# A change to a kernel

A Trainium2 kernel in raw Bass. Each change is traced through the code before it is run; then its result is given, and at the end why.

## The inputs

From the reference program:

~~~python
kernel_name = 'mk_adj_preln_d2_adj_r2_5f3689'
~~~

The reference program's inputs, by name, type and shape:

~~~text
x: float32 [4096, 128]
adj: float32 [4096, 4096]
L0_gnn_weight: float32 [128, 128]
L0_gnn_bias: float32 [128]
L1_gnn_context: float32 [4096, 256]
L1_gnn_W_common: float32 [128, 256]
L1_gnn_w_left: float32 [128]
L1_gnn_b_left: float32 []
L1_gnn_w_right: float32 [128]
L1_gnn_b_right: float32 []
~~~

## The kernel

This version passes the check below. Parts that the changes do not touch are left out, as marked.

~~~python
import math
from contextlib import ExitStack
import concourse.bass as bass
from concourse import mybir
F32 = mybir.dt.float32
F16 = mybir.dt.float16
BF16 = mybir.dt.bfloat16
I8 = mybir.dt.int8
I32 = mybir.dt.int32
F8 = mybir.dt.float8e4
ALU = mybir.AluOpType
ACT = mybir.ActivationFunctionType
AX_X = mybir.AxisListType.X
RMAX = bass.bass_isa.ReduceOp.max
P = 128
Q = 32
NQ = P // Q
L = 4
CH = L * P
XSLOTS = 4
HB = 2
HALVES = L // HB
TSLOTS = 4
XT_AHEAD = 4
BESIDE = 8
HIGH_BY_ACT = 5
CLIPPED_BY_POOL = 2
LOW, HIGH = range(NQ // 2), range(NQ // 2, NQ)
MIN_NORM2 = 1e-30
MAX_NORM = 1.0 - 1e-5
ARTANH_RIM = 6.103033822758835
ARTANH_CLIP = 1.0 - 1e-7
LN_EPS = 1e-5
SLOPE = 0.2
SCALE = 4096.0
ONES = 2.0 ** -15 * (1.0 + 0x383838 / 2.0 ** 23)
EDGE_SCALE, EDGE_BIAS = -2.0 ** 60, 2.0 ** -80
class Steps:
    def __init__(self, eng, sem, base=0):
        self.eng, self.sem, self.base, self.n = eng, sem, base, 0
    def __call__(self, ins):
        self.n += 1
        ins.then_inc(self.sem, 1)
        self.eng.wait_ge(self.sem, self.base + self.n)
def bass_two_graph_layers(nc, x, adj, weight, bias, context, w_common, w_left, b_left, w_right, b_right, out):
    N, D = x.shape
    C = context.shape[1]
    NK = N // P
    NC = N // CH
    TH = NC * HALVES
    GW = 2 * D + 2
    assert D == P and NC % 2 == 0 and NC >= 4 and w_common.shape == (P, C)
    with ExitStack() as ctx:
        def sb(name, shape, dt):
            return ctx.enter_context(nc.sbuf_tensor(name, shape, dt))
        def sem(name):
            return ctx.enter_context(nc.semaphore(name))
        mask = sb("mask", [P, NC, NK, CH], I8)
        h2_room = sb("h2_room", [P, NK * D * 4], I8)
        XT_BYTES = NK * D * 4
        SLOTS = 4
# ... lines 62 to 64 left out
        room = sb("room", [P, max(phase_1_bytes, phase_2_bytes) + CH * 4], I8)
# ... lines 66 to 75 left out
        constants = sb("constants", [P, 5], F32)
        def view(tensor, offset, shape, dt):
            size = {F32: 4, F16: 2, I32: 4, I8: 1, F8: 1}[dt]
            n = 1
            for s in shape:
                n *= s
            v = tensor[:, offset:offset + n * size].bitcast(dt)
            if len(shape) == 2:
                v = v.rearrange("p (a b) -> p a b", a=shape[0])
            if len(shape) == 3:
                v = v.rearrange("p (a b c) -> p a b c", a=shape[0], b=shape[1])
            return v
        o = 0
        xt = view(room, o, [NK, D], F32)
        o += NK * D * 4
        loaded = view(room, o, [XSLOTS, L * NQ, L * Q], F32)
        o += XSLOTS * CH * L * 4
        turned = view(room, o, [TSLOTS, CH], F32)
        o = room.shape[1] - CH * 4
        support_T = view(room, o, [CH], F32)
        nl_at = XT_BYTES
        assert (NC - XSLOTS) % XSLOTS == 0
        nl_even = view(room, nl_at, [CH], F32)
        o = nl_at + CH * 4
        G = [None, None]
# ... lines 101 to 104 left out
        def halves_of(dt, shape):
            n = L * CH
            return ([view(room, at * slot_bytes + half * n, shape, dt) for at in range(SLOTS)] for half in (0, 1))
# ... lines 108 to 124 left out
        def tmp(shape):
            n = 4
            for d in shape:
                n *= d
            place[0] -= n
            assert place[0] >= NK * CH
            return view(scratch, place[0], shape, F32)
        cx = tmp([NK, C])
        w_wide, Wc = tmp([2, P]), tmp([C])
        x_in, h, mx = tmp([NK, D]), tmp([NK, D]), tmp([NK, D + 1])
        W_in, WT, b_colv, hb_colv = tmp([D]), tmp([D + 1]), tmp([1]), tmp([1])
        bias_b, hb, b_sq = tmp([D]), tmp([D]), tmp([D])
        hT, fb = tmp([2, L * P]), tmp([XT_AHEAD, D])
        stats0, mv0 = tmp([NK, 6]), tmp([NK, 2])
        sv, table_cells = tmp([26, NK]), tmp([5])
        def products_in(t):
            return t.rearrange("p k d -> p (k d)")[:, 0:BESIDE * C].rearrange("p (k c) -> p k c", c=C)
# ... lines 142 to 144 left out
        def late(shape):
            nonlocal spare_at
            at = spare_at
            spare_at += math.prod(shape) * 4
            assert spare_at <= NK * D * 4
            return view(h2_room, at, shape, F32)
        v_rows, lr, extreme, neg_l = late([2, C]), late([2, NK]), late([2]), late([NK])
        wlr, top_row, neg_rows = late([4]), late([P]), late([NK])
        assert NK == Q
        ps = ctx.enter_context(nc.psum_tensor("ps", [P, 8, 512], F32))
        acc = [ps[:, 0, :], ps[:, 1, :]]
        support, sq1, sq2 = (ps[:, n, :].rearrange("p (l d) -> p l d", l=L) for n in (5, 6, 7))
        ps_hT = [ps[:, 0, :], ps[:, 1, :]]
        ps_mx = [ps[:, n:n + 2, 0:2 * (D + 1)].rearrange("p n (a d) -> p n a d", a=2) for n in (2, 6)]
        ps_v, ps_W = ps[:, 4, :], ps[:, 5, 0:P + 1]
        nl_dram = nc.dram_tensor("neg_left", (NK, P), F32, kind="Internal").ap()
        top_dram = nc.dram_tensor("top_right", (P, 1), F32, kind="Internal").ap()
# ... lines 162 to 164 left out
        adj_in = [sem(f"adj_loaded_{s}") for s in range(XSLOTS)]
        block_turned, block_multiplied, half_signed = sem("block_turned"), sem("block_multiplied"), sem("half_signed")
# ... lines 167 to 177 left out
        tangent_scales, fb_ready, xt_ready = sem("tangent_scales"), sem("fb_ready"), sem("xt_ready")
# ... lines 179 to 185 left out
        support_copied, support_turned = sem("support_copied"), sem("support_turned")
# ... lines 187 to 194 left out
        edges_ready, signs_ready, compared, coded = (sem("edges_ready"), sem("signs_ready"), sem("compared"),
                                                     sem("coded"))
        parts_ready, parts_used = sem("parts_ready"), sem("parts_used")
        rows_summed, neg_scaled, rows_taken = sem("rows_summed"), sem("neg_scaled"), sem("rows_taken")
        recip_ready, summed_read, final_step = sem("recip_ready"), sem("summed_read"), sem("final_step")
        y_relu, rest0_scaled, head0_ready = sem("y_relu"), sem("rest0_scaled"), sem("head0_ready")
        x1_loaded, y_ready, out_stored = sem("x1_loaded"), sem("y_ready"), sem("out_stored")
        def nodes(t):
            return t.rearrange("(s b l q) d -> s b q l d", b=NQ, l=L, q=Q)
        x_n, out_n = nodes(x), nodes(out)
        cx_l = context.rearrange("(s b l q) d -> l b q s d", b=NQ, l=L, q=Q)
        adj_n = adj.rearrange("(s r p) (g b j) -> s g b p r j", r=CH // Q, p=Q, b=NQ, j=L * Q)
        def pick(view_, c):
            if isinstance(c, int):
                return view_[c]
            v = view_[bass.ds(c, 1)]
            names = "abdefg"[:len(v.shape) - 1]
            return v.rearrange(f"z {' '.join(names)} -> (z {names[0]}) {' '.join(names[1:])}")
        def chunked(eng, chunk):
            chunk(0, 0)
            chunk(1, 1)
            with eng.Fori(1, NC // 2) as pair:
                chunk(pair * 2, 0)
                chunk(pair * 2 + 1, 1)
        def cols(t, start, n):
            return t[:, start:start + n] if isinstance(start, int) else t[:, bass.ds(start, n)]
        def nl_count(c, parity):
            if isinstance(c, int):
                return 16 * (c // 2 + 1)
            return c * 8 + (8 if parity else 16)
        def slot(c, g):
            return g % SLOTS
        def slot_free(eng, c, g):
            if g >= SLOTS:
                eng.wait_ge(parts_used, c * (NC - 1) + g - SLOTS + 1)
            elif not (isinstance(c, int) and c == 0):
                if g == SLOTS - 1:
                    eng.wait_ge(rows_summed, c * L)
                else:
                    eng.wait_ge(parts_used, c * (NC - 1) - (NC - 1) + g + SLOTS + 1)
        def compared_by_dve(c, g):
            return L if isinstance(c, int) and c == 0 and g == 0 else HB
        def by_l(t, l, j=None):
            v = t.rearrange("p (s l) d -> p l s d", l=L)[:, l]
            return v if j is None else v[:, j * L:(j + 1) * L]
        def four(g):
            return slice(g * L, (g + 1) * L)
        block = ctx.enter_context(nc.Block())
        @block.sync
        def _(sp):
            def load_x_in(g, blocks):
                for b in blocks:
                    sp.dma_start(x_in[b * Q:(b + 1) * Q, four(g)], x_n[g, b]).then_inc(x_in_sem[g], 16)
            for g in range(NC):
                load_x_in(g, LOW if g < HIGH_BY_ACT else range(NQ))
            for g in range(NC):
                sp.wait_ge(x_in_sem[g], 16 * NQ)
            def load_context():
                for l in range(L):
                    for b in range(NQ):
                        sp.dma_start(by_l(cx, l)[b * Q:(b + 1) * Q], cx_l[l, b]).then_inc(cx_in[l], 16)
            def load(c):
                for g in range(NC):
                    first_tiles = c == 0 and g < XSLOTS
                    if not first_tiles:
                        sp.wait_ge(block_turned, c * NK + L * (g - XSLOTS + 1))
                    for b in (0, 2, 1, 3) if first_tiles else LOW:
                        sp.dma_start(loaded[b * Q:(b + 1) * Q, g % XSLOTS], adj_n[c, g, b]).then_inc(
                            adj_in[g % XSLOTS], 16)
                    if c == 0 and g == XSLOTS - 1:
                        load_context()
            def neg_left_row(c, parity):
                sp.dma_start(nl[parity], (nl_dram[c * L:(c + 1) * L] if isinstance(c, int) else
                                          nl_dram[bass.ds(c * L, L)]).rearrange("(a l) p -> a (l p)", a=1)
                             .broadcast_to([P, CH])).then_inc(nl_loaded[parity], 16)
            for c in range(NC):
                load(c)
            sp.wait_ge(nl_stored, 16 * NQ)
            sp.wait_ge(block_turned, NC * NK - (XSLOTS - 1) * L)
            neg_left_row(0, 0)
            def rows_out(p):
                os = pick(out_n, p)
                for b in range(NQ):
                    sp.dma_start(x1k[b * Q:(b + 1) * Q], os[b]).then_inc(x1_loaded, 16)
                sp.wait_ge(y_ready, p + 1)
                for b in range(NQ):
                    sp.dma_start(os[b], y[b * Q:(b + 1) * Q]).then_inc(out_stored, 16)
            def chunk_of_phase_2(c, parity):
                sp.wait_ge(parts_ready, c * NC - NC)
                neg_left_row(c, parity)
                rows_out(c - 2)
            sp.wait_ge(x1_ready, NC)
            neg_left_row(1, 1)
            sp.wait_ge(x1_stored, NC * 16 * NQ)
            sp.wait_ge(rest_ready, NK)
            sp.wait_ge(rest0_ready, NC)
            with sp.Fori(1, NC // 2) as pair:
                chunk_of_phase_2(pair * 2, 0)
                chunk_of_phase_2(pair * 2 + 1, 1)
            rows_out(NC - 2)
            for b in range(NQ):
                sp.dma_start(x1k[b * Q:(b + 1) * Q], out_n[NC - 1, b]).then_inc(x1_loaded, 16)
            for l in range(0, L, 2):
                sp.wait_ge(y_ready, NC + l // 2)
                for b in range(NQ):
                    sp.dma_start(out_n[NC - 1, b][:, l:l + 2], y[b * Q:(b + 1) * Q, l:l + 2]).then_inc(out_stored, 16)
            sp.wait_ge(out_stored, (NC + 1) * 16 * NQ)
        @block.gpsimd
        def _(pool):
# ... lines 304 to 318 left out
            def power(dst, src, exponent):
                n = src.shape[1]
                return nc.gpsimd.tensor_tensor(dst, src, exponent.broadcast_to([P, n]), ALU.pow)
            def square_h(g):
                pool.wait_ge(h_ready, g + 1)
                pool.wait_ge(clipped, g + 1)
                nc.gpsimd.tensor_tensor(x_in[:, four(g), :], h[:, four(g), :], h[:, four(g), :], ALU.mult).then_inc(
                    h_squared, 1)
# ... lines 327 to 341 left out
            def product_of(w, part):
                ks = slice(part * BESIDE, (part + 1) * BESIDE)
                room_of = first_products if part == last_part else products
                side(tt(room_of, cx[:, ks, :], v_rows[:, w, :].unsqueeze(1).broadcast_to([P, BESIDE, C]), ALU.mult))
            def sum_of(w, part):
                ks = slice(part * BESIDE, (part + 1) * BESIDE)
                room_of = first_products if part == last_part else products
                n = C // 2
                while n:
                    dst = room_of[:, :, 0:n] if n > 1 else lr[:, w, ks].unsqueeze(2)
                    side(tt(dst, room_of[:, :, 0:n], room_of[:, :, n:2 * n], ALU.add))
                    n //= 2
            def sums_and_rows():
                tt(r_col[:], lr[:, 1, :], wlr[:, 3:4].broadcast_to([P, NK]), ALU.add).then_inc(r_ready, 1)
                side(tt(lr[:, 0, :], lr[:, 0, :], wlr[:, 2:3].broadcast_to([P, NK]), ALU.add))
                tt(neg_l, constants[:, 2:3].broadcast_to([P, NK]), lr[:, 0, :], ALU.subtract).then_inc(neg_ready, 1)
            def store_largest():
                pool.wait_ge(neg_turned, 1)
                for b in range(NQ):
                    pool.dma_start(nl_dram[:, b * Q:(b + 1) * Q], neg_rows[b * Q:(b + 1) * Q]).then_inc(nl_stored, 16)
                pool.wait_ge(top_ready, 1)
                pool.dma_start(top_dram, extreme[:, 0:1]).then_inc(top_stored, 16)
            def everyones_largest():
                pool.wait_ge(top_stored, 16)
                pool.dma_start(top_row, top_dram.rearrange("p a -> a p").broadcast_to([P, P])).then_inc(top_loaded, 16)
            def exponents():
                pool.wait_ge(top_ready, 2)
                R = extreme[:, 1:2].broadcast_to([P, NK])
                side(tt(a_col, lr[:, 0, :], R, ALU.add))
                side(tt(s1_col, r_col[:], R, ALU.subtract))
                side(tt(b_col, a_col, constants[:, 0:1].broadcast_to([P, NK]), ALU.mult))
                side(tt(s0_col, s1_col, constants[:, 0:1].broadcast_to([P, NK]), ALU.mult))
                nc.gpsimd.tensor_scalar(lr[:, 0, :], a_col, 0.0, None, ALU.max)
                side(nc.gpsimd.tensor_scalar(neg_l, a_col, 0.0, SLOPE, ALU.min, ALU.mult))
                side(tt(lr[:, 0, :], lr[:, 0, :], neg_l, ALU.add))
                tt(a_col, a_col, lr[:, 0, :], ALU.subtract).then_inc(exponents_ready, 1)
                tt(b_col, b_col, lr[:, 0, :], ALU.subtract).then_inc(exponents_ready, 1)
            def scaled_weights():
                pool.wait_ge(exponentials_done, 1)
                two = factors[:, 2:4, :].rearrange("p a k -> p (a k)")
                tt(two, two, constants[:, 1:2].broadcast_to([P, 2 * NK]), ALU.mult).then_inc(factors_ready, 1)
            part_order = [last_part] + list(range(last_part))
            turns = [(w, part) for part in part_order for w in range(2)]
            def beside(n):
                w, part = turns[n // 2] if n < 2 * len(turns) else (None, None)
                if part is not None:
                    product_of(w, part) if n % 2 == 0 else sum_of(w, part)
                elif n == 2 * len(turns):
                    sums_and_rows()
                elif n == 2 * len(turns) + 1:
                    store_largest()
                elif n == 2 * len(turns) + 2:
                    everyones_largest()
                elif n == 2 * len(turns) + 3:
                    exponents()
            def shrink(p):
                UI, RN, F, VN = (post[:, a:a + L] for a in (8, 12, 20, 24))
                pool.wait_ge(sums_ready, p + 1)
                chain = Steps(pool, post_step, p * POOL_POST)
                chain(tt(post[:, 8:16], post[:, 0:8], powers[:], ALU.pow))
                chain(nc.gpsimd.tensor_scalar(F, UI, ARTANH_RIM, 1.0, ALU.mult, ALU.min))
                tt(VN, F, RN, ALU.mult).then_inc(shrunk_ready, 1)
                chain(tt(post[:, 16:20], post[:, 4:8], powers[:, 0:L], ALU.pow))
            def residual(p):
                INV, TH_, TF, CO = (post[:, a:a + L] for a in (16, 28, 32, 56))
                pool.wait_ge(tanh_ready, p + 1)
                chain = Steps(pool, post_step, p * POOL_POST + 3)
                chain(nc.gpsimd.tensor_scalar(TF, TH_, MAX_NORM, None, ALU.min))
                chain(tt(CO, TF, INV, ALU.mult))
                chain(tt(relu_u[:], relu_u[:], CO.unsqueeze(2).broadcast_to([P, L, D]), ALU.mult))
                pool.wait_ge(xk_loaded, p * (16 * NQ) + 16 * NQ)
                tt(xk[:], relu_u[:], xk[:], ALU.add).then_inc(x1_ready, 1)
            def affine(p):
                pool.wait_ge(var_ready, p + 1)
                chain = Steps(pool, post_step, p * POOL_POST + 6)
                nc.gpsimd.tensor_scalar(post[:, 44:48], mv[:, :, 0], -1.0, None, ALU.mult)
                chain(tt(post[:, 48:52], post[:, 40:44], powers[:, 0:L], ALU.pow))
                tt(post[:, 36:40], post[:, 44:48], post[:, 48:52], ALU.mult).then_inc(norm2_ready, 1)
            POOL_POST = 7
            def store_x1(p):
                pool.wait_ge(x1_ready, p + 1)
                for b in range(NQ):
                    pool.dma_start(out_n[p, b], xk[b * Q:(b + 1) * Q]).then_inc(x1_stored, 16)
            def load_x(p):
                if p:
                    pool.wait_ge(x1_stored, p * (16 * NQ))
                    pool.wait_ge(h2_ready, p)
                for b in range(NQ):
                    pool.dma_start(xk[b * Q:(b + 1) * Q], x_n[p, b]).then_inc(xk_loaded, 16)
# ... lines 431 to 468 left out
            def last_steps(c, parity):
                step = Steps(pool, pool_step, c)
                pool.wait_ge(recip_ready, c + 1)
                if not (isinstance(c, int) and c == 0):
                    pool.wait_ge(out_stored, c * (16 * NQ))
                step(nc.gpsimd.tensor_tensor(y, summed[:, :, 0:D], summed[:, :, D:2 * D], ALU.add))
                ins = nc.gpsimd.tensor_tensor(y, y, post[:, 52:52 + L].unsqueeze(2).broadcast_to([P, L, D]), ALU.mult)
                ins.then_inc(summed_read, 1)
                pool.wait_ge(y_relu, c + 1)
                pool.wait_ge(x1_loaded, c * (16 * NQ) + 16 * NQ)
                nc.gpsimd.tensor_tensor(y, y, x1k, ALU.add).then_inc(y_ready, 1)
            last_steps(0, 0)
            last_steps(1, 1)
# ... lines 482 to 486 left out
        def _(pe):
            pe.wait_ge(ident_made, 1)
            pe.wait_ge(weights_in, 16 * 3)
            def turn_h(g):
                pe.wait_ge(h_ready, g + 1)
                pe.wait_ge(clipped, g + 1)
                if g >= 2:
                    pe.wait_ge(hT_copied, g - 1)
                for n in range(L):
                    mm = pe.transpose(ps_hT[g % 2][:, n * P:(n + 1) * P], h[:, g * L + n, :], ident[:])
                mm.then_inc(hT_turned, 1)
            def times_W(g):
                pe.wait_ge(hT_copied, g + 1)
                if g == 0:
                    pe.wait_ge(wt_copied, 1)
                if g >= 2:
                    pe.wait_ge(mx_copied, g - 1)
                    pe.wait_ge(mx_squared, g - 1)
                for n in range(L):
                    mm = pe.matmul(ps_mx[g % 2][:, n // 2, n % 2, :], hT[:, g % 2, n * P:(n + 1) * P], WT, start=True,
                                   stop=True)
                mm.then_inc(mx_done, 1)
            pe.transpose(ps_W[:, 0:P], W_in, ident[:]).then_inc(small_turned, 1)
            turn_h(0)
# ... lines 511 to 517 left out
            for w in range(2):
                mm = pe.matmul(ps_v[:, w * C:(w + 1) * C], w_wide[:, w, :], Wc, start=True, stop=True)
            mm.then_inc(v_made, 1)
            def turn_support(p):
                pe.wait_ge(support_copied, p + 1)
                if not (isinstance(p, int) and p == 0):
                    pe.wait_ge(relu_ready, p)
                    pe.wait_ge(u_squared, p)
                for l in range(L):
                    mm = pe.transpose(support[:, l, :], support_T[:, l * P:(l + 1) * P], ident[:])
                mm.then_inc(support_turned, 1)
            def product(c, parity):
                number = isinstance(c, int)
                if not number or c >= 2:
                    pe.wait_ge(support_copied, c - 1)
                for k in range(NK):
                    pe.wait_ge(block_turned, c * NK + k + 1)
                    if number and c == 0:
                        pe.wait_ge(xt_ready, k + 1)
                    pe.matmul(acc[parity], xt[:, k, :], turned[:, k % TSLOTS, :],
                              start=(k == 0), stop=(k == NK - 1)).then_inc(block_multiplied, 1)
                    if k == 2 and not (number and c == 0):
                        turn_support(c - 1)
            chunked(pe, product)
            turn_support(NC - 1)
            def attend(c, parity):
                number = isinstance(c, int)
                for g in range(NC):
                    pe.wait_ge(parts_ready, c * NC + g + 1)
                    for t in range(L):
# ... lines 548 to 562 left out
                        if g == NC - 1:
                            mm.then_inc(rows_summed, 1)
                        elif t == L - 1:
                            mm.then_inc(parts_used, 1)
            for c_ in range(NC):
                attend(c_, c_ % 2)
        @block.scalar
        def _(act):
            act.dma_start(W_in, weight).then_inc(weights_in, 16)
            act.dma_start(b_colv, bias.rearrange("(d a) -> d a", a=1)).then_inc(weights_in, 16)
            act.dma_start(bias_b, bias.rearrange("(a d) -> a d", a=1).broadcast_to([P, D])).then_inc(weights_in, 16)
            def load_high(rows, g):
                for b in HIGH:
                    act.dma_start(loaded[b * Q:(b + 1) * Q, g % XSLOTS], rows[g, b]).then_inc(adj_in[g % XSLOTS], 16)
            for g in range(HIGH_BY_ACT):
                for b in HIGH:
                    act.dma_start(x_in[b * Q:(b + 1) * Q, four(g)], x_n[g, b]).then_inc(x_in_sem[g], 16)
            def copy_hT(g):
                act.wait_ge(hT_turned, g + 1)
                if g >= 2:
                    act.wait_ge(mx_done, g - 1)
                nc.scalar.activation(hT[:, g % 2, :], ps_hT[g % 2], ACT.Copy).then_inc(hT_copied, 1)
            def copy_mx(g):
                act.wait_ge(mx_done, g + 1)
                nc.scalar.activation(mx[:, four(g), :].rearrange("p (n a) d -> p n a d", a=2), ps_mx[g % 2],
                                     ACT.Copy).then_inc(mx_copied, 1)
                act.wait_ge(h_squared, g + 1)
                nc.scalar.activation(h[:, four(g), :].rearrange("p (n a) d -> p n a d", a=2), ps_mx[g % 2][:, :, :, 0:D],
                                     ACT.Square).then_inc(mx_squared, 1)
            for g in range(NC):
                copy_hT(g)
                if g == 0:
                    act.wait_ge(bias_powers, 1)
                    nc.scalar.activation(post[:, 2:3], post[:, 1:2], ACT.Tanh).then_inc(bias_tanh, 1)
                    act.wait_ge(small_turned, 2)
                    nc.scalar.activation(WT, ps_W, ACT.Copy).then_inc(wt_copied, 1)
                if g >= 1:
                    copy_mx(g - 1)
            copy_mx(NC - 1)
            act.wait_ge(powers_made, 1)
            for n, (asked, count, fn, row, rows, done) in enumerate((
# ... lines 604 to 606 left out
                nc.scalar.activation(table_cells[:, n:n + 1], powers[:, L:L + 1], fn)
                act.wait_ge(asked, count)
                nc.scalar.activation(sv[:, row:row + rows, :], sv[:, row:row + rows, :], fn).then_inc(done, 1)
                if n == 0:
                    act.wait_ge(v_made, 1)
                    nc.scalar.activation(v_rows.rearrange("p a b -> p (a b)"), ps_v, ACT.Copy).then_inc(v_copied, 1)
            def bias_part(k):
                if k >= XT_AHEAD:
                    act.wait_ge(xt_ready, k - XT_AHEAD + 1)
                nc.scalar.activation(fb[:, k % XT_AHEAD, :], hb, ACT.Copy, scale=sv[:, 14, k:k + 1]).then_inc(
                    fb_ready, 1)
            act.wait_ge(tangent_scales, 1)
            for k in range(XT_AHEAD):
                bias_part(k)
            def post_steps(p):
                row = p * L
                def copy():
                    act.wait_ge(block_multiplied, p * NK + NK)
                    if not (isinstance(p, int) and p == 0):
                        act.wait_ge(support_turned, p)
                    nc.scalar.activation(support_T[:], acc_of[0], ACT.Copy).then_inc(support_copied, 1)
                def squares():
                    act.wait_ge(relu_ready, p + 1)
                    nc.scalar.activation(sq1, support, ACT.Square).then_inc(u_squared, 1)
                    nc.scalar.activation(sq2, relu_u[:], ACT.Square).then_inc(relu_squared, 1)
                def tanh():
                    act.wait_ge(shrunk_ready, p + 1)
                    nc.scalar.activation(post[:, 28:32], post[:, 24:28], ACT.Tanh).then_inc(tanh_ready, 1)
                def normed():
                    act.wait_ge(norm2_ready, p + 1)
                    if isinstance(p, int) and p == NC - 1:
                        act.wait_ge(rest0_ready, 1)
                    for l in range(L):
                        dst = (h2[:, row + l, :] if isinstance(p, int) else
                               h2[:, bass.ds(row + l, 1), :].rearrange("p o d -> p (o d)"))
                        ins = nc.scalar.activation(dst, xk[:, l, :], ACT.Relu, bias=post[:, 36 + l:37 + l],
                                                   scale=post[:, 48 + l:49 + l])
                    ins.then_inc(h2_ready, 1)
                return copy, squares, tanh, normed
            acc_of = [None]
            def signs(c, parity):
# ... lines 648 to 651 left out
                    copy, squares, tanh, _ = post_steps(c - 1)
                    steps = {0: copy, 4: squares, 9: tanh}
                if c >= 2:
                    steps[2] = post_steps(c - 2)[3]
                if c == NC - 1:
                    steps[7] = exponentials
                mc = mask[:, c] if number else mask[:, bass.ds(c, 1)].rearrange("p o k i -> p (o k) i")
                for half in range(TH):
                    act.wait_ge(block_turned, c * NK + HB * (half + 1))
                    slots = half % HALVES * HB
                    nc.scalar.activation(mc[:, half * HB:(half + 1) * HB, :], turned[:, slots:slots + HB, :],
                                         ACT.Sign, bias=constants[:, 4:5], scale=EDGE_SCALE).then_inc(
                        half_signed, 1)
                    if number and c == 0:
                        for k in range(XT_AHEAD + half * HB, min(NK, XT_AHEAD + (half + 1) * HB)):
                            bias_part(k)
                    if half in steps:
                        steps[half]()
                    if half % HALVES == HALVES - 1:
                        tile = half // HALVES + XSLOTS
                        if tile < NC:
                            load_high(adj_n[c], tile)
                        elif c < NC - 1:
                            load_high(adj_n[c + 1], tile - NC)
            def exponentials():
                act.wait_ge(exponents_ready, 2)
                every = factors[:].rearrange("p a k -> p (a k)")
                nc.scalar.activation(every, every, ACT.Exp).then_inc(exponentials_done, 1)
            for c in range(NC):
                signs(c, c % 2)
# ... lines 682 to 686 left out
            def heads(g):
                act.wait_ge(h2_ready, g + 1)
                for k in range(g * L, g * L + L):
                    nc.scalar.activation(G[1][:, k, 0:D], h2[:, k, :], ACT.Copy,
                                         scale=s1_col[:, k:k + 1]).then_inc(head_ready, 1)
            def edge_signs(c, parity):
                number = isinstance(c, int)
                for g in range(NC):
# ... lines 695 to 698 left out
                    if compared_by_dve(c, g) < L:
                        slot_free(act, c, g)
                        if not (number and c == 0) and g == 0 or number and c == 0 and g == 1:
                            act.wait_ge(nl_loaded[parity], nl_count(c, parity))
                        for kk in range(compared_by_dve(c, g), L):
                            k = g * L + kk
# ... lines 705 to 715 left out
            def relu_rows(p):
                act.wait_ge(summed_read, p + 1)
                nc.scalar.activation(y, y, ACT.Relu).then_inc(y_relu, 1)
            def scale_rows(p):
                for t in range(L):
                    act.wait_ge(rows_summed, p * L + t + 1)
                    if not (isinstance(p, int) and p == 0 and t < 2):
                        act.wait_ge(rows_taken, p * L + t - 1)
                    nc.scalar.activation(neg_part[:, t % 2, :], ps[:, 2 * t, 0:GW], ACT.Copy,
                                         scale=cols(b_col, p * L + t, 1)).then_inc(neg_scaled, 1)
            chunked(act, edge_signs)
            scale_rows(NC - 1)
        @block.vector
        def _(dve):
# ... lines 730 to 732 left out
            def stats_of_x(g):
                dve.wait_ge(x_in_sem[g], 16 * NQ)
                for k in range(g * L, (g + 1) * L):
                    ins = v.bn_stats(stats0[:, k, :], x_in[:, k, :])
                ins.then_inc(spread0_ready, 1)
            def means_of_x(g):
                dve.wait_ge(spread0_ready, g + 1)
                for k in range(g * L, (g + 1) * L):
                    ins = v.bn_aggr(mv0[:, k, :], stats0[:, k, :])
                ins.then_inc(mean0_ready, 1)
            def bias_squares():
                dve.wait_ge(weights_in, 16 * 3)
                step(v.tensor_tensor(b_sq, bias_b, bias_b, ALU.mult))
                step(v.reduce_sum(post[:, 0:1], b_sq, AX_X))
                v.tensor_scalar(post[:, 0:1], post[:, 0:1], MIN_NORM2, None, ALU.max).then_inc(bias_summed, 1)
            def bias_column():
                dve.wait_ge(bias_tanh, 1)
                step(v.scalar_tensor_tensor(out=post[:, 4:5], in0=post[:, 2:3], scalar=MAX_NORM, in1=post[:, 3:4],
                                            op0=ALU.min, op1=ALU.mult))
                v.tensor_scalar(hb_colv, b_colv, post[:, 4:5], None, ALU.mult).then_inc(bias_ready, 1)
            def bias_rows():
                step(v.tensor_scalar(hb, bias_b, post[:, 4:5], None, ALU.mult))
                step(v.tensor_tensor(b_sq, hb, hb, ALU.mult))
                v.reduce_sum(b2, b_sq, AX_X)
            def inverse_variances():
                dve.wait_ge(mean0_ready, NC)
                step(v.tensor_scalar(sv[:, 0, :], mv0[:, :, 1], LN_EPS, None, ALU.add))
                v.reciprocal(sv[:, 2, :], sv[:, 0, :])
            def turn_block(c, k):
                g, l = k // L, k % L
                if l == 0:
                    dve.wait_ge(adj_in[g % XSLOTS], c * (16 * NQ * NC // XSLOTS) + 16 * NQ * (g // XSLOTS + 1))
                if not (isinstance(c, int) and c == 0 and k < TSLOTS):
                    dve.wait_ge(block_multiplied, c * NK + k - TSLOTS + 1)
                    if k % HB == 0:
                        dve.wait_ge(half_signed, c * TH + (k - TSLOTS) // HB + 1)
                v.transpose(
                    turned[:, k % TSLOTS, :].rearrange("p (l b i) -> p b l i", l=L, b=NQ),
                    loaded[:, g % XSLOTS, :, l * Q:(l + 1) * Q].rearrange("p (b l) q -> p b l q", b=NQ)).then_inc(
                    block_turned, 1)
            def norms_of_h(g):
                dve.wait_ge(h_squared, g + 1)
                v.reduce_sum(sv[:, 7, four(g)], x_in[:, four(g), :], AX_X)
            def norms_of_mx(g):
                dve.wait_ge(mx_squared, g + 1)
                return v.reduce_sum(sv[:, 6, four(g)], h[:, four(g), :], AX_X)
            def clip(g):
                dve.wait_ge(mean0_ready, g + 1)
                for k in range(g * L + CLIPPED_BY_POOL, (g + 1) * L):
                    ins = v.tensor_scalar(h[:, k, :], x_in[:, k, :], mv0[:, k, 0:1], 0.0, ALU.subtract, ALU.max)
                ins.then_inc(clipped, 1)
# ... lines 784 to 808 left out
            MB = mx[:, :, D]
            def artanh_over(n, inv, dst, cap, asked):
# ... lines 811 to 813 left out
                v.tensor_scalar(lo, p, 1.0, None, ALU.add)
                v.tensor_scalar(hi, p, -1.0, 1.0, ALU.mult, ALU.add).then_inc(act_asked, 1)
                step(v.tensor_tensor(q, p, p, ALU.mult))
                step(v.tensor_scalar(s, q, 1.0 / 13, None, ALU.mult))
# ... lines 818 to 827 left out
            step(v.tensor_tensor(HN, sv[:, 7, :], sv[:, 2, :], ALU.mult))
            v.tensor_scalar(sv[:, 5:8, :], sv[:, 5:8, :], MIN_NORM2, None, ALU.max).then_inc(roots_asked, 1)
            turn_block(0, 0)
            dve.wait_ge(roots_done, 1)
            step(v.reciprocal(sv[:, 24:26, :], sv[:, 6:8, :]))
            artanh_over(HN, sv[:, 25, :], T1, ARTANH_CLIP, 1)
            v.tensor_tensor(sv[:, 11, :], T1, MN, ALU.mult).then_inc(act_asked, 1)
            turn_block(0, 1)
            dve.wait_ge(act_done, 2)
# ... lines 837 to 839 left out
            XY = sv[:, 16, :]
            step(v.tensor_tensor(XY, P1, MB, ALU.mult))
            step(v.tensor_scalar(XY, XY, 2.0, 1.0, ALU.mult, ALU.add))
            A, B, DEN = sv[:, 17, :], sv[:, 18, :], sv[:, 19, :]
# ... lines 844 to 861 left out
            step(v.reciprocal(sv[:, 24, :], HN))
            artanh_over(HN, sv[:, 24, :], T1, MAX_NORM, 3)
            v.tensor_tensor(T2, B, T1, ALU.mult)
            v.tensor_tensor(T1, A, T1, ALU.mult).then_inc(tangent_scales, 1)
            turn_block(0, 3)
            dve.wait_ge(tangent_scales, 1)
            def tangent(k):
                dve.wait_ge(fb_ready, k + 1)
                v.scalar_tensor_tensor(out=xt[:, k, :], in0=mx[:, k, 0:D], scalar=T1[:, k:k + 1],
                                       in1=fb[:, k % XT_AHEAD, :], op0=ALU.mult, op1=ALU.add).then_inc(xt_ready, 1)
            POST = 3
            def post_steps(p):
                first = isinstance(p, int) and p == 0
                chain = Steps(dve, dve_step, p * POST + step.n)
                def relu():
                    dve.wait_ge(support_turned, p + 1)
                    if not first:
                        dve.wait_ge(x1_ready, p)
                    v.tensor_scalar(relu_u[:], support, 0.0, None, ALU.max).then_inc(relu_ready, 1)
                def sums_u():
                    dve.wait_ge(u_squared, p + 1)
                    v.reduce_sum(post[:, 0:4], sq1, AX_X)
                def sums_relu():
                    dve.wait_ge(relu_squared, p + 1)
                    chain(v.reduce_sum(post[:, 4:8], sq2, AX_X))
                    v.tensor_scalar(post[:, 0:8], post[:, 0:8], MIN_NORM2, None, ALU.max).then_inc(sums_ready, 1)
                def spread(ls):
                    if ls[0] == 0:
                        dve.wait_ge(x1_ready, p + 1)
                    for l in ls:
                        ins = v.bn_stats(stats[:, l, :], xk[:, l, :])
                    if ls[-1] == L - 1:
                        chain(ins)
                def variance():
                    v.memset(post[:, 61:62], 0.0)
                    for l in range(L):
                        ins = v.bn_aggr(mv[:, l, :], stats[:, l, :])
                    chain(ins)
                    v.tensor_scalar(post[:, 40:44], mv[:, :, 1], LN_EPS, None, ALU.add).then_inc(var_ready, 1)
                return {7: relu, 12: sums_u, 13: sums_relu, 28: lambda: spread((0, 1)), 29: lambda: spread((2, 3)),
                        30: variance}
            def turn(c, parity):
                number = isinstance(c, int)
                steps = {} if number and c == 0 else post_steps(c - 1)
                for k in range(NK):
                    if not (number and c == 0 and k < TSLOTS):
                        turn_block(c, k)
                    if number and c == 0:
                        tangent(k)
                    if k in steps:
                        steps[k]()
                    if c == NC - 2 and k == 15:
                        dve.wait_ge(r_ready, 1)
                        v.reduce_max(extreme[:, 0:1], r_col[:], AX_X).then_inc(top_ready, 1)
                        dve.wait_ge(neg_ready, 1)
# ... lines 917 to 922 left out
            last = [f for _, f in sorted(post_steps(NC - 1).items())]
            def compare(c, parity, g):
                slot_free(dve, c, g)
                for kk in range(compared_by_dve(c, g)):
                    k = g * L + kk
                    ins = v.tensor_scalar(signs_of[slot(c, g)][:, kk, :], nl[parity], r_col[:, k:k + 1], -1.0,
                                          ALU.is_gt, ALU.mult)
                ins.then_inc(compared, 1)
            ones = constants[:, 3:4].bitcast(I32)
            def edges_of(c, g):
                return mask_words[:, c, g, :] if isinstance(c, int) else mask_words[:, bass.ds(c, 1), g, :].rearrange(
                    "p o w -> p (o w)")
            def part_neg(c, g):
                n = slot(c, g)
                dve.wait_ge(compared, c * NC + g + 1)
                if compared_by_dve(c, g) < L:
                    dve.wait_ge(signs_ready, c * NC + g)
                v.scalar_tensor_tensor(out=neg_words[n], in0=edges_of(c, g), scalar=ones, in1=neg_words[n],
                                       op0=ALU.bitwise_and, op1=ALU.bitwise_and).then_inc(coded, 1)
            def part_pos(c, g):
                n = slot(c, g)
                dve.wait_ge(coded, c * NC + g + 1)
                v.scalar_tensor_tensor(out=pos_words[n], in0=edges_of(c, g), scalar=ones, in1=neg_words[n],
                                       op0=ALU.bitwise_and, op1=ALU.bitwise_xor).then_inc(parts_ready, 1)
            dve.wait_ge(block_multiplied, (NC - 1) * NK + NK // 2)
            dve.wait_ge(half_signed, TH)
            dve.wait_ge(nl_loaded[0], 16)
# ... lines 950 to 952 left out
            part_pos(0, 0)
            dve.wait_ge(block_multiplied, NC * NK)
            dve.wait_ge(half_signed, NC * TH)
            dve.wait_ge(factors_ready, 1)
# ... lines 957 to 964 left out
            def rests(g):
                for k in range(g * L, g * L + L):
                    dve.wait_ge(head_ready, k + 1)
                    v.scalar_tensor_tensor(out=G[1][:, k, D:2 * D], in0=h2[:, k, :], scalar=s1_col[:, k:k + 1],
                                           in1=G[1][:, k, 0:D], op0=ALU.mult, op1=ALU.subtract).then_inc(
                        rest_ready, 1)
            def split(c, parity):
                number = isinstance(c, int)
                first = number and c == 0
# ... lines 974 to 990 left out
            def take(p, t):
                if t == 0 and not (isinstance(p, int) and p == 0):
                    dve.wait_ge(summed_read, p)
                dve.wait_ge(neg_scaled, p * L + t + 1)
                v.scalar_tensor_tensor(out=summed[:, t, :], in0=ps[:, 2 * t + 1, 0:GW],
                                       scalar=cols(a_col, p * L + t, 1), in1=neg_part[:, t % 2, :],
                                       op0=ALU.mult, op1=ALU.add).then_inc(rows_taken, 1)
            def take_rows(p):
                for t in range(L):
                    take(p, t)
                dve.wait_ge(rows_taken, p * L + L)
                v.tensor_tensor(post[:, 56:60], summed[:, :, 2 * D], summed[:, :, 2 * D + 1], ALU.add).then_inc(
                    weights_summed, 1)
                dve.wait_ge(weights_summed, p + 1)
                v.reciprocal(post[:, 52:56], post[:, 56:60]).then_inc(recip_ready, 1)
# ... lines 1006 to 1022 left out
_INS = ['x', 'adj', 'L0_gnn_weight', 'L0_gnn_bias', 'L1_gnn_context', 'L1_gnn_W_common', 'L1_gnn_w_left',
        'L1_gnn_b_left', 'L1_gnn_w_right', 'L1_gnn_b_right']
_OUTS = [((4096, 128), 'float32')]
def kernel(**inputs):
# ... lines 1027 to 1032 left out
    for name in _INS:
# ... lines 1034 to 1037 left out
        args.append(nc.dram_tensor(f"in_{name}_dram", a.shape, _mybir.dt.from_np(a.dtype), kind="ExternalInput").ap())
    for i, (shape, dtype) in enumerate(_OUTS):
        dt = _mybir.dt.from_np(_np.dtype(dtype))
        args.append(nc.dram_tensor(f"out_{i}_dram", shape, dt, kind="ExternalOutput").ap())
# ... lines 1042 to 1045 left out
~~~

## The check

Each version is built for the chip and then run in the instruction-level simulator with its race detector on. The run must end, and the outputs must be finite and agree with the reference within bounds. A version can fail by a data race, a semaphore race, a deadlock, NaN or inf, wrong values, a read of memory that it has not written, or a refusal by the build. The simulator fills memory that was never written with NaN and refuses most reads of bytes that still belong to an earlier tile.

## Change 1, to the kernel above

~~~diff
--- before.py
+++ after.py
@@ -18,6 +18,8 @@
 L = 4
 CH = L * P
 XSLOTS = 4
+W = L * NQ * 16
+RH = L * NQ // 2
 HB = 2
 HALVES = L // HB
 TSLOTS = 4
@@ -88,7 +90,7 @@
         o = 0
         xt = view(room, o, [NK, D], F32)
         o += NK * D * 4
-        loaded = view(room, o, [XSLOTS, L * NQ, L * Q], F32)
+        loaded = view(room, o, [XSLOTS, RH, W], F32)
         o += XSLOTS * CH * L * 4
         turned = view(room, o, [TSLOTS, CH], F32)
         o = room.shape[1] - CH * 4
@@ -152,7 +154,7 @@
         wlr, top_row, neg_rows = late([4]), late([P]), late([NK])
         assert NK == Q
         ps = ctx.enter_context(nc.psum_tensor("ps", [P, 8, 512], F32))
-        acc = [ps[:, 0, :], ps[:, 1, :]]
+        acc = [ps[:, 2 * n:2 * n + 2, 0:CH // 2] for n in (0, 1)]
         support, sq1, sq2 = (ps[:, n, :].rearrange("p (l d) -> p l d", l=L) for n in (5, 6, 7))
         ps_hT = [ps[:, 0, :], ps[:, 1, :]]
         ps_mx = [ps[:, n:n + 2, 0:2 * (D + 1)].rearrange("p n (a d) -> p n a d", a=2) for n in (2, 6)]
@@ -200,10 +202,18 @@
         y_relu, rest0_scaled, head0_ready = sem("y_relu"), sem("rest0_scaled"), sem("head0_ready")
         x1_loaded, y_ready, out_stored = sem("x1_loaded"), sem("y_ready"), sem("out_stored")
         def nodes(t):
-            return t.rearrange("(s b l q) d -> s b q l d", b=NQ, l=L, q=Q)
+            return t.rearrange("(l b s q) d -> s b q l d", b=NQ, l=L, q=Q)
         x_n, out_n = nodes(x), nodes(out)
-        cx_l = context.rearrange("(s b l q) d -> l b q s d", b=NQ, l=L, q=Q)
-        adj_n = adj.rearrange("(s r p) (g b j) -> s g b p r j", r=CH // Q, p=Q, b=NQ, j=L * Q)
+        cx_l = context.rearrange("(l b s q) d -> l b q s d", b=NQ, l=L, q=Q)
+        adj_n = adj.rearrange("(h r s q) (l b j) -> s l h b q r j", h=2, r=RH, q=Q, b=NQ, j=W)
+        def load_tile(eng, c, tile, quarters):
+            for b in quarters:
+                eng.dma_start(loaded[b * Q:(b + 1) * Q, tile % XSLOTS],
+                              adj_n[c, tile // 2, tile % 2, b]).then_inc(adj_in[tile % XSLOTS], 16)
+        def blocks_of(unit):
+            first = unit % L * 2 * L + unit // (2 * L)
+            return first, first + L
+        tangent_order = [k for unit in range(NK) if unit // L % 2 == 0 for k in blocks_of(unit)]
         def pick(view_, c):
             if isinstance(c, int):
                 return view_[c]
@@ -258,9 +268,7 @@
                     first_tiles = c == 0 and g < XSLOTS
                     if not first_tiles:
                         sp.wait_ge(block_turned, c * NK + L * (g - XSLOTS + 1))
-                    for b in (0, 2, 1, 3) if first_tiles else LOW:
-                        sp.dma_start(loaded[b * Q:(b + 1) * Q, g % XSLOTS], adj_n[c, g, b]).then_inc(
-                            adj_in[g % XSLOTS], 16)
+                    load_tile(sp, c, g, (0, 2, 1, 3) if first_tiles else LOW)
                     if c == 0 and g == XSLOTS - 1:
                         load_context()
             def neg_left_row(c, parity):
@@ -533,9 +541,12 @@
                 for k in range(NK):
                     pe.wait_ge(block_turned, c * NK + k + 1)
                     if number and c == 0:
-                        pe.wait_ge(xt_ready, k + 1)
-                    pe.matmul(acc[parity], xt[:, k, :], turned[:, k % TSLOTS, :],
-                              start=(k == 0), stop=(k == NK - 1)).then_inc(block_multiplied, 1)
+                        pe.wait_ge(xt_ready, tangent_order.index(blocks_of(k)[1]) + 1)
+                    for j in range(2):
+                        mm = pe.matmul(acc[parity][:, k // L % 2], xt[:, blocks_of(k)[j], :],
+                                       turned[:, k % TSLOTS, j * (CH // 2):(j + 1) * (CH // 2)],
+                                       start=(k in (0, L) and j == 0), stop=(k in (NK - L - 1, NK - 1) and j == 1))
+                    mm.then_inc(block_multiplied, 1)
                     if k == 2 and not (number and c == 0):
                         turn_support(c - 1)
             chunked(pe, product)
@@ -571,9 +582,6 @@
             act.dma_start(W_in, weight).then_inc(weights_in, 16)
             act.dma_start(b_colv, bias.rearrange("(d a) -> d a", a=1)).then_inc(weights_in, 16)
             act.dma_start(bias_b, bias.rearrange("(a d) -> a d", a=1).broadcast_to([P, D])).then_inc(weights_in, 16)
-            def load_high(rows, g):
-                for b in HIGH:
-                    act.dma_start(loaded[b * Q:(b + 1) * Q, g % XSLOTS], rows[g, b]).then_inc(adj_in[g % XSLOTS], 16)
             for g in range(HIGH_BY_ACT):
                 for b in HIGH:
                     act.dma_start(x_in[b * Q:(b + 1) * Q, four(g)], x_n[g, b]).then_inc(x_in_sem[g], 16)
@@ -610,21 +618,23 @@
                 if n == 0:
                     act.wait_ge(v_made, 1)
                     nc.scalar.activation(v_rows.rearrange("p a b -> p (a b)"), ps_v, ACT.Copy).then_inc(v_copied, 1)
-            def bias_part(k):
-                if k >= XT_AHEAD:
-                    act.wait_ge(xt_ready, k - XT_AHEAD + 1)
-                nc.scalar.activation(fb[:, k % XT_AHEAD, :], hb, ACT.Copy, scale=sv[:, 14, k:k + 1]).then_inc(
+            def bias_part(n):
+                if n >= XT_AHEAD:
+                    act.wait_ge(xt_ready, n - XT_AHEAD + 1)
+                k = tangent_order[n]
+                nc.scalar.activation(fb[:, n % XT_AHEAD, :], hb, ACT.Copy, scale=sv[:, 14, k:k + 1]).then_inc(
                     fb_ready, 1)
             act.wait_ge(tangent_scales, 1)
-            for k in range(XT_AHEAD):
-                bias_part(k)
+            for n in range(XT_AHEAD):
+                bias_part(n)
             def post_steps(p):
                 row = p * L
                 def copy():
                     act.wait_ge(block_multiplied, p * NK + NK)
                     if not (isinstance(p, int) and p == 0):
                         act.wait_ge(support_turned, p)
-                    nc.scalar.activation(support_T[:], acc_of[0], ACT.Copy).then_inc(support_copied, 1)
+                    nc.scalar.activation(support_T[:].rearrange("p (h n) -> p h n", h=2), acc_of[0],
+                                         ACT.Copy).then_inc(support_copied, 1)
                 def squares():
                     act.wait_ge(relu_ready, p + 1)
                     nc.scalar.activation(sq1, support, ACT.Square).then_inc(u_squared, 1)
@@ -655,24 +665,26 @@
                     steps[2] = post_steps(c - 2)[3]
                 if c == NC - 1:
                     steps[7] = exponentials
-                mc = mask[:, c] if number else mask[:, bass.ds(c, 1)].rearrange("p o k i -> p (o k) i")
+                mc = mask[:, c].rearrange("p (s l) (h i) -> p l h s i", l=L, h=2)
                 for half in range(TH):
                     act.wait_ge(block_turned, c * NK + HB * (half + 1))
                     slots = half % HALVES * HB
-                    nc.scalar.activation(mc[:, half * HB:(half + 1) * HB, :], turned[:, slots:slots + HB, :],
+                    l, h, s = half // (2 * HALVES), half // HALVES % 2, half % HALVES * L
+                    nc.scalar.activation(mc[:, l, h, s:s + L],
+                                         turned[:, slots:slots + HB, :].rearrange("p s (j i) -> p (s j) i", j=2),
                                          ACT.Sign, bias=constants[:, 4:5], scale=EDGE_SCALE).then_inc(
                         half_signed, 1)
                     if number and c == 0:
-                        for k in range(XT_AHEAD + half * HB, min(NK, XT_AHEAD + (half + 1) * HB)):
-                            bias_part(k)
+                        for n in range(XT_AHEAD + half * HB, min(NK, XT_AHEAD + (half + 1) * HB)):
+                            bias_part(n)
                     if half in steps:
                         steps[half]()
                     if half % HALVES == HALVES - 1:
                         tile = half // HALVES + XSLOTS
                         if tile < NC:
-                            load_high(adj_n[c], tile)
+                            load_tile(act, c, tile, HIGH)
                         elif c < NC - 1:
-                            load_high(adj_n[c + 1], tile - NC)
+                            load_tile(act, c + 1, tile - NC, HIGH)
             def exponentials():
                 act.wait_ge(exponents_ready, 2)
                 every = factors[:].rearrange("p a k -> p (a k)")
@@ -767,8 +779,8 @@
                     if k % HB == 0:
                         dve.wait_ge(half_signed, c * TH + (k - TSLOTS) // HB + 1)
                 v.transpose(
-                    turned[:, k % TSLOTS, :].rearrange("p (l b i) -> p b l i", l=L, b=NQ),
-                    loaded[:, g % XSLOTS, :, l * Q:(l + 1) * Q].rearrange("p (b l) q -> p b l q", b=NQ)).then_inc(
+                    turned[:, k % TSLOTS, :].rearrange("p (j r i) -> p j r i", j=2, r=RH),
+                    loaded[:, g % XSLOTS, :, 2 * l * Q:2 * (l + 1) * Q].rearrange("p r (j q) -> p j r q", j=2)).then_inc(
                     block_turned, 1)
             def norms_of_h(g):
                 dve.wait_ge(h_squared, g + 1)
@@ -865,10 +877,11 @@
             v.tensor_tensor(T1, A, T1, ALU.mult).then_inc(tangent_scales, 1)
             turn_block(0, 3)
             dve.wait_ge(tangent_scales, 1)
-            def tangent(k):
-                dve.wait_ge(fb_ready, k + 1)
+            def tangent(n):
+                dve.wait_ge(fb_ready, n + 1)
+                k = tangent_order[n]
                 v.scalar_tensor_tensor(out=xt[:, k, :], in0=mx[:, k, 0:D], scalar=T1[:, k:k + 1],
-                                       in1=fb[:, k % XT_AHEAD, :], op0=ALU.mult, op1=ALU.add).then_inc(xt_ready, 1)
+                                       in1=fb[:, n % XT_AHEAD, :], op0=ALU.mult, op1=ALU.add).then_inc(xt_ready, 1)
             POST = 3
             def post_steps(p):
                 first = isinstance(p, int) and p == 0
@@ -906,8 +919,9 @@
                 for k in range(NK):
                     if not (number and c == 0 and k < TSLOTS):
                         turn_block(c, k)
-                    if number and c == 0:
-                        tangent(k)
+                    if number and c == 0 and k // L % 2 == 0:
+                        for k_ in blocks_of(k):
+                            tangent(tangent_order.index(k_))
                     if k in steps:
                         steps[k]()
                     if c == NC - 2 and k == 15:
~~~

### Trace

1. The hunks in order:
 - Constants `W` = 256 and `RH` = 8.
 - `loaded` view becomes [4, 8, 256] F32.
 - `acc` becomes PSUM banks 0-1 and 2-3, 256 columns in each bank.
 - `nodes`, `cx_l` and `adj_n` get a new node order. `load_tile`, `blocks_of` and `tangent_order` are new.
 - SP tile loads go through `load_tile`.
 - PE `product`: two matmuls per unit, new `xt_ready` count, new start/stop.
 - ACT: `load_high` removed, `bias_part` follows `tangent_order`, the support copy is two-banked, `signs` writes the mask scattered.
 - DVE: new transpose views, `tangent` and its pacing.

2. Do the loads fit? `loaded` held 4·16·128 elements and now holds 4·8·256, the same 8192. `adj_n[c, tile // 2, tile % 2, b]` has shape [32, 8, 256], which equals `loaded[b*Q:(b+1)*Q, slot]`. Each tile still gets four DMAs, 64 counts on `adj_in`. SP still waits for `block_turned`, and ACT loads after the `block_turned` wait of its half. The counts close.

3. Does the transposed block carry the right nodes? For tile (l, h) and quarter u, `turned[b*32+q, j, r, i]` is adj at row h·2048+r·256+c·32+i and column l·1024+b·256+(2u+j)·32+q. Under `(l b s q)` that column is block s·4+l with s = 2u+j. `blocks_of(unit)` gives 8u+l and 8u+l+4, which matches. The row is column h·256+r·32+i of the chunk, which equals l·128+b·32+q. That is what `support_T` and the row of `nl_dram` expect.

4. Accumulation: `acc[parity][:, k // L % 2]` puts h=0 in one bank and h=1 in the next. Starts are at k=0 and k=4, stops at 27 and 31, each the first or last unit of its bank. The Trainium skill says a `first_mm` clears one bank only, so the two groups do not disturb each other. Banks 2-3 were `ps_mx[0]`. Its ACT reads are done before `tangent_scales`, `fb_ready` and `xt_ready`, on which PE waits. Reuse after two chunks is covered by `pe.wait_ge(support_copied, c - 1)`. `attend` comes after `turn_support(NC - 1)`, which waits for eight copies.

5. Can chunk 0 lock up? `tangent_order` is 0,4,...,28, then 1,5,..., a permutation of 32.
 - At k=2 tangents 4 and 5 need `fb_ready` 6. That comes from half 0, which waits for `block_turned` 2 and `xt_ready` 1, 2.
 - `turn_block(0, 4)` needs `block_multiplied` 1, whose unit needs `xt_ready` 2, given at k=0.
 - At k=11 tangents 14 and 15 need half 5, `block_turned` 12, and block 11 is turned just before.
 - At k=27 tangents 30 and 31 need half 13, `block_turned` 28, which is given.
 
 Slot reuse of `fb` waits for `xt_ready` n-3. No cycle.

6. Mask: for a half, l = half//4, h = half//2%2 and s = half%2·4. The source `(s j)` has 4 rows of 256 and the destination has 4 blocks of 256, with the same order as step 3. Chunk 0 of the mask is read after `dve.wait_ge(half_signed, TH)`, the whole chunk, so scattered filling does no harm there. Later mask chunks overlay the temporaries. `cx` lies at the top, in the last chunk, and DVE waits for `r_ready` in chunk NC-2, before any turn of chunk 7. The rooms for the products are defined in left-out lines, so that part stays open.

7. `pick(out_n, p)` merges a one-element dimension whose stride (32 rows) no longer matches b (4·256 rows). Does the builder accept that? `edges_of` already merges `p o w -> p (o w)` across `mask_words[:, bass.ds(c, 1), g, :]`, where o's stride skips all eight groups of a chunk. A one-element dimension therefore merges.

8. Who else depends on the order in which `xt` is read? Phase 2 puts its slots at `view(room, at * slot_bytes + half * n, ...)` with n = L·CH = 2048 bytes. Slot 0 is bytes 0-4095 of `room`, and `xt = view(room, 0, [NK, D], F32)` starts at byte 0 with 512 bytes a block. Slot 0 lies over `xt` blocks 0-7. Before the slots are filled DVE waits only for `block_multiplied, (NC - 1) * NK + NK // 2` = 240, `half_signed` TH and `nl_loaded[0]`. After that `part_pos(0, 0)` is printed, and only then `dve.wait_ge(block_multiplied, NC * NK)`.

9. The count 240 meant that units 0-15 of chunk 7 had read blocks 0-15, the lower 8192 bytes. Now units 16-31 read blocks with l = 2 and 3. Unit 16 reads blocks 2 and 6, and unit 28 reads 3 and 7.

10. Does something stronger order DVE? The last `turn_block(7, 31)` waits for `block_multiplied` 7·32+28 = 252, so units 0-27 are done. Units 28-31 remain. Before, they read blocks 28-31, bytes 14336 and up, away from slot 0. Now unit 28 reads block 3 (bytes 1536-2047) and block 7 (3584-4095). Whichever half `pos_words[0]` names, 0-2047 or 2048-4095, it covers one of them.

11. Could `nl_loaded[0]` close this? SP sends that row after `block_turned` ≥ 256-12 = 244, which PE's last units do not enter. `half_signed` TH is chunk 0. `coded` and `compared` come from DVE, and `compared_by_dve(0, 0)` is L. A run of all `last` steps earlier would order it through `support_turned`, and some lines between are left out. But the following printed wait for `NC * NK` shows this work placed before the end of the product. No printed line orders PE's read of `xt` block 3 or 7 in unit 28 against the DVE writes of slot 0.

12. Weighing: indices, banks, counts and pacing close. The early start of phase 2 does not: its wait relied on ascending reads of `xt`, and the change altered that order without the wait. The detector should report a race between PE reads of `xt` in chunk 7 and DVE writes into slot 0, whatever the timing. Wrong values would be at most a later effect.

Verdict before the run: it fails with a data race (chance of passing: 10 in 100).

### Result

The version failed with a data race.

~~~text
RaceCondition: Single-core race (core 0)
WRITE(room) without proper synchronization with prior op READ(room) which is PE instruction #601, but this WRITE is only synchronized with PE instructions through #600.
Prior Instruction I-1727 :  PE Matmult wait:S[block_turned]>=R[PE_tmp_1724] out=[dt.float32@ps_set+1536:[[4096, 128], [1, 256]]] in=[dt.float32@room_set+12288:[[14848, 128], [1, 256]], dt.float32@room_set+384:[[14848, 128], [1, 128]]] start_tensor_calc=False stop_tensor_calc=False tile_size=(128, 128) tile_position=(0, 0) 
Current Instruction I-6104 : DVE TensorScalarPtr out=[dt.int8@room_set+1536:[[59392, 128], [1, 512]]] in=[dt.float32@room_set+4096:[[14848, 128], [1, 512]], dt.float32@r_col_set+3:[[32, 128], [1, 1]], -1] op0=AluOpType.is_gt reverse0=False op1=AluOpType.mult reverse1=False apply_transpose=False is_tensor_scalar_addr=False is_scalar_tensor_tensor=False is_tensor_tensor_scan=False negate_second_output=False  update:S[compared]++1
~~~

## Trying a fix

Steps 8 to 10 found this. `room_set+384` is byte 1536, `xt` block 3; `ps_set+1536` is bank 3, hence unit 28. The DVE write at 1536 is the fourth compare of slot 0. A repair can order these writes after the last units; the wait for 240 is too low for this layout of `xt`.

~~~diff
--- before.py
+++ after.py
@@ -959,5 +959,5 @@
                 v.scalar_tensor_tensor(out=pos_words[n], in0=edges_of(c, g), scalar=ones, in1=neg_words[n],
                                        op0=ALU.bitwise_and, op1=ALU.bitwise_xor).then_inc(parts_ready, 1)
-            dve.wait_ge(block_multiplied, (NC - 1) * NK + NK // 2)
+            dve.wait_ge(block_multiplied, NC * NK)
             dve.wait_ge(half_signed, TH)
             dve.wait_ge(nl_loaded[0], 16)
~~~

A count of 256 puts every read of `xt` before the first write of slot 0. It cannot lock up: all blocks are turned by then, and the last units of PE ask nothing further of DVE. ACT's share of slot 1 is likely ordered by its last support copy, which waits for 256 too. What remains is a fault hidden later in phase 2, or values disturbed through a left-out line that assumes the old node order. Chance of passing: 85 in 100.

The patched version passed the check.

The run confirms the wait as the fault and shows no second one; the patched version was not run on a chip. The patch cures the race but adds more order than needed: slot 0 lies over blocks 0-7, last read by unit 28, so for the writes to slot 0 a count of 253 would do. The three left-out lines before `part_pos(0, 0)` could hold writes to other slots, which would need their own count. The patch gives up the overlap of the first compares with at most the last four units of chunk 7's product: the last `turn_block` of DVE already waited for 252. That the last support copy orders ACT's share of slot 1 is a guess at left-out lines.

## Why change 1 failed

The deciding rule is that a read must be ordered before the overwrite of its bytes. The check's race detector enforces it, and the Trainium skill's architecture page calls unsynchronised access to the same memory a real hazard. Before the change, ascending reads protected slot 0: a count of 240 meant that its blocks had been read for the last time. A chip could multiply by sign bytes (not run).

The trace in hindsight. Steps 8 to 10 decided it: slot 0 over blocks 0-7, the waits 240 and 252, and unit 28 reading blocks 3 and 7. The writer that the message names is the `signs_of` write in `compare`, where step 10 reasoned from `pos_words[0]`.

Step 6 is false in "`cx` lies at the top, in the last chunk". The copy of `ps_v` (512 columns) into `v_rows` makes C 256, so `cx` takes 32·256·4 = 32768 bytes, while a mask chunk takes 16384.

Steps 6, 8 and 11 leaned on left-out lines. The patched version's pass settles the rooms for the products, the merge in `pick` and the chunk 0 pacing for the simulator.

To carry over. When a change alters the order in which a loop reads a buffer, recheck each early reuse of that buffer gated by a count partway through the loop: list which blocks the remaining trips still read and compare their bytes with the new writer's.
